# A change to a kernel

A Trainium2 kernel in raw Bass. Each change is traced through the code before it is run; then its result is given, and at the end why.

## The inputs

From the reference program:

~~~python
kernel_name = 'mk_adj_preln_d4_adj_r2_6d0a5b'
~~~

The reference program's inputs, by name, type and shape:

~~~text
x: float32 [16, 512, 128]
adj: float32 [512, 512]
L0_gnn_W1: float32 [256, 128]
L0_gnn_b1: float32 [256]
L0_gnn_g1: float32 [256]
L0_gnn_be1: float32 [256]
L0_gnn_W2: float32 [128, 256]
L0_gnn_b2: float32 [128]
L0_gnn_g2: float32 [128]
L0_gnn_be2: float32 [128]
L1_gnn_Wg0: float32 [128, 128]
L1_gnn_bg0: float32 [128]
L1_gnn_Wg1: float32 [128, 128]
L1_gnn_bg1: float32 [128]
L1_gnn_Wih: float32 [4, 512, 128]
L1_gnn_Whh: float32 [4, 512, 128]
L1_gnn_bih: float32 [4, 512]
L1_gnn_bhh: float32 [4, 512]
L2_gnn_w1_loop: float32 [128, 128]
L2_gnn_w1_neigh: float32 [128, 128]
L2_gnn_b1: float32 [128]
L2_gnn_w2_loop: float32 [128, 128]
L2_gnn_w2_neigh: float32 [128, 128]
L2_gnn_b2: float32 [128]
L3_gnn_Wc: float32 [128, 128]
L3_gnn_bc: float32 [128]
L3_gnn_g1: float32 [128]
L3_gnn_be1: float32 [128]
L3_gnn_Wq: float32 [128, 128]
L3_gnn_Wk: float32 [128, 128]
L3_gnn_Wv: float32 [128, 128]
L3_gnn_Wo: float32 [128, 128]
L3_gnn_bo: float32 [128]
L3_gnn_g2: float32 [128]
L3_gnn_be2: float32 [128]
L3_gnn_W1: float32 [128, 256]
L3_gnn_b1: float32 [256]
L3_gnn_W2: float32 [256, 128]
L3_gnn_b2: float32 [128]
L3_gnn_g3: float32 [128]
L3_gnn_be3: float32 [128]
~~~

## The kernel

This version passes the check below. Parts that the changes do not touch are left out, as marked.

~~~python
import concourse.bass as bass
from concourse import mybir
from contextlib import ExitStack
P = 128
F32 = mybir.dt.float32
F32R = mybir.dt.float32r
ALU = mybir.AluOpType
ACT = mybir.ActivationFunctionType
X_AXIS = mybir.AxisListType.X
GRAPHS, NODES, D = 16, 512, 128
NT = NODES // P
TILES = GRAPHS * NT
# ... lines 13 to 26 left out
SPLIT_WEIGHTS = ["L1_Wg1", "L2_w1_loop", "L2_w2_loop"]
T_W1, T_W2, T_WIH, T_WHH, T_BLOCKS = 0, 2, 4, 20, 36
def build(nc, d, out):
    with ExitStack() as ctx:
        def sb(name, shape, dt=F32):
            return ctx.enter_context(nc.sbuf_tensor(name, shape, dt))
        def sem(name):
            return ctx.enter_context(nc.semaphore(name))
        X = sb("X", [P, TILES, D])
        MV = sb("MV", [P, 2, NT, 2])
        RSTD = sb("RSTD", [P, TILES])
        NBIAS = sb("NBIAS", [P, TILES])
# ... lines 39 to 54 left out
        AFF = sb("AFF", [P, 8])
        until2 = ctx.enter_context(ExitStack())
        adjH = until2.enter_context(nc.sbuf_tensor("adjH", [P, NT, NODES], F32R))
        adjL = until2.enter_context(nc.sbuf_tensor("adjL", [P, NT, NODES], F32R))
        WH = until2.enter_context(nc.sbuf_tensor("WH", [P, len(SPLIT_WEIGHTS), D], F32R))
        WL = until2.enter_context(nc.sbuf_tensor("WL", [P, len(SPLIT_WEIGHTS), D], F32R))
        early = ctx.enter_context(ExitStack())
        def early_sb(name, shape, dt=F32):
            return early.enter_context(nc.sbuf_tensor(name, shape, dt))
        WT = early_sb("WT", [P, T_BLOCKS, P])
        AhatT = early_sb("AhatT", [P, NT, NODES])
        BM0 = early_sb("BM0", [P, NT, D])
        BM1 = early_sb("BM1", [P, NODES])
        GB = early_sb("GB", [P, 16])
        def col(name, j=0):
            at = COLS[name][0] + j
            return COL[:, at:at + 1]
# ... lines 72 to 75 left out
        def wsq(name):
            return WSQ[:, SQUARE_WEIGHTS.index(name), :]
# ... lines 78 to 86 left out
        ln = LayerNormSems("ln")
        def alone(eng):
            eng.sem_inc(passed, 1)
# ... lines 90 to 114 left out
        def dve_x_stats(eng, s, b, k, written=None, ahead=3):
            eng.wait_ge(x_loaded, 16)
            if written is not None:
                eng.wait_ge(written, b + ahead)
                alone(eng)
            dve_row_stats(eng, s, b, k, lambda i: X[:, 4 * b + i, :])
        def pool_x_rstd(eng, s, b, k):
            pool_rstd(eng, s, b, k, RSTD[:, bass.ds(4 * b, 4)], NBIAS[:, bass.ds(4 * b, 4)])
        def act_norm_relu(b, dst):
            for i in range(NT):
                last = a.activation(dst[:, i, :], X[:, 4 * b + i, :], ACT.Relu,
                                    bias=NBIAS[:, bass.ds(4 * b + i, 1)], scale=RSTD[:, bass.ds(4 * b + i, 1)])
            return last
# ... lines 128 to 132 left out
        def over_nodes_split(ps, high, low, mat_high, mat_low, stop=True):
            for m in range(NT):
                t.matmul(ps, low[:, m, :], mat_high[:, m, :], start=m == 0, stop=False)
                t.matmul(ps, high[:, m, :], mat_low[:, m, :], start=False, stop=False)
                last = t.matmul(ps, high[:, m, :], mat_high[:, m, :], start=False, stop=stop and m == NT - 1)
            return last
        def weights_split(ps, w_high, w_low, high, low, start=True):
            t.matmul(ps, w_low, high, start=start, stop=False)
            t.matmul(ps, w_high, low, start=False, stop=False)
            return t.matmul(ps, w_high, high, start=False, stop=True)
        def to_node_major(ps, feat, w):
            for i in range(NT):
                last = t.matmul(ps[:, i, :], feat[:, bass.ts(i, P)], w, start=True, stop=True)
            return last
        def transposes(ps, blocks):
            for i, x in enumerate(blocks):
                last = t.transpose(ps[:, i, :], x, ident[:])
            return last
        def pairs(eng, body):
            with eng.Fori(0, GRAPHS // 4 - 1) as i:
                for slot in (0, 2):
# ... lines 154 to 159 stand in the diff
                    body(2 * i + slot, slot)
        with ExitStack() as pctx:
            def psb(name, shape, dt=F32):
                return pctx.enter_context(nc.sbuf_tensor(name, shape, dt))
            adjN = psb("adjN", [P, NT, NODES])
            WR = psb("WR", [P, T_BLOCKS, P])
            VR = psb("VR", [NCOLS, P])
            S = psb("S", [P, NT, NODES])
# ... lines 168 to 176 left out
            ps4 = pctx.enter_context(nc.psum_tensor("ps4", [P, NT, NODES], F32))
# ... lines 178 to 198 left out
            with nc.Block() as block:
                @block.sync
                def _(sp):
                    sp.dma_start(adjN[:], d["adj"].rearrange("(t p) m -> p t m", p=P)).then_inc(d_adj, 16)
                    sp.dma_start(X[:], x_view).then_inc(x_loaded, 16)
                    for name in COLS:
                        at, w = COLS[name]
                        src = d[name]
                        src = src.rearrange("l (g p) -> (l g) p", p=P) if w == 16 else src.rearrange("(c p) -> c p", p=P)
# ... lines 208 to 392 left out
        with ExitStack() as pctx:
# ... lines 394 to 396 left out
            hn = psb("hn", [P, 4, NT, D])
            agg = psb("agg", [P, 2, NODES])
# ... lines 399 to 403 left out
            a_norm, a_agg, a_aggc, a_h, a_hc, a_st = (sem(f"s0_{n}") for n in ("norm", "agg", "aggc", "h", "hc", "st"))
# ... lines 405 to 429 left out
                    def body(b, slot, more):
                        if more:
                            for k in range(2):
                                act_norm_relu(b + 2 + k, hn[:, (slot + 2 + k) % 4]).then_inc(a_norm, 1)
                        for k in range(2):
                            act.wait_ge(a_agg, b + k + 1)
                            a.activation(agg[:, k, :], psg[:, k, :], ACT.Copy).then_inc(a_aggc, 1)
# ... lines 437 to 470 left out
                    def body(b, slot):
                        dve.wait_ge(a_h, b + 1)
                        for h in range(2):
                            last = v.tensor_scalar(H1[:, h, b, :], psh[:, slot, h, :], col("L0_b1", h), None, ALU.add)
                        last.then_inc(a_hc, 1)
                        dve.wait_ge(a_hc, b + 3)
                        for h in range(2):
                            last = v.bn_stats(bst[:, h, b, :], H1[:, h, b, :])
                        last.then_inc(a_st, 1)
# ... lines 480 to 487 left out
            with ExitStack() as qctx, nc.Block() as block:
                psy = qctx.enter_context(nc.psum_tensor("s0_psy", [P, 2, NODES], F32))
                @block.scalar
                def _(act):
                    def body(b, slot):
                        act.wait_ge(b_y, b + 1)
                        for h in range(2):
                            last = a.activation(hr[:, slot, h, :], H1[:, h, b, :], ACT.Relu,
                                                bias=AFF[:, 2 + h:3 + h], scale=AFF[:, h:h + 1])
                        last.then_inc(b_hr, 1)
# ... lines 498 to 501 left out
                    def body(b, slot):
                        pe.wait_ge(b_hr, b + 1)
                        pe.wait_ge(b_yc, b + 1)
                        for h in range(2):
                            last = t.matmul(psy[:, slot, :], WT[:, T_W2 + h, :], hr[:, slot, h, :], start=h == 0, stop=h == 1)
                        last.then_inc(b_y, 1)
# ... lines 508 to 511 left out
                    def body(b, slot):
                        dve.wait_ge(b_y, b + 3)
                        v.tensor_scalar(Y[:, b, :], psy[:, slot, :], col("L0_b2"), None, ALU.add).then_inc(b_yc, 1)
                        dve.wait_ge(b_yc, b + 3)
                        v.bn_stats(bst[:, 2, b, :], Y[:, b, :]).then_inc(b_st, 1)
# ... lines 517 to 524 left out
            with ExitStack() as qctx, nc.Block() as block:
                pst = qctx.enter_context(nc.psum_tensor("s0_pst", [P, 2, NT, P], F32))
                @block.scalar
                def _(act):
                    def body(b, slot):
                        act.wait_ge(c_t, b + 1)
                        a.activation(agg[:, slot, :], Y[:, b, :], ACT.Identity, bias=AFF[:, 5:6], scale=AFF[:, 4:5]).then_inc(c_aff, 1)
                    every(act, body)
                @block.tensor
                def _(pe):
                    pe.sem_inc(c_t, 2)
                    def body(b, slot):
                        pe.wait_ge(c_aff, b + 1)
                        pe.wait_ge(c_x, b + 1)
                        transposes(pst[:, slot], [agg[:, slot, i * P:(i + 1) * P] for i in range(NT)]).then_inc(c_t, 1)
                    every(pe, body)
                @block.vector
                def _(dve):
                    dve.sem_inc(c_x, 2)
                    def body(b, slot):
                        dve.wait_ge(c_t, b + 3)
                        xb = X[:, bass.ds(4 * b, 4), :]
                        v.tensor_tensor(xb, xb, pst[:, slot], ALU.add).then_inc(c_x, 1)
                        dve_x_stats(dve, ln, b, slot, c_x)
                    every(dve, body)
                @block.gpsimd
                def _(pool):
                    every(pool, lambda b, slot: pool_x_rstd(pool, ln, b, slot))
        with ExitStack() as pctx:
# ... lines 554 to 641 stand in the diff
                chunks = 4 // chunk_graphs
                if p == 1:
                    cells += [(1, c, c, 1, 0, None) for c in range(4)]
                    continue
                base = len(cells)
                for step_t in range(p):
                    for c in range(chunks):
# ... lines 649 to 665 left out
            with ExitStack() as qctx, nc.Block() as block:
                LG = qctx.enter_context(nc.sbuf_tensor("LG", [P, 2, 4, NODES], F32))
                GA = qctx.enter_context(nc.sbuf_tensor("GA", [P, 2, 4, NODES], F32))
                CC = qctx.enter_context(nc.sbuf_tensor("CC", [P, 2, NODES], F32))
                HB = qctx.enter_context(nc.sbuf_tensor("HB", [P, 2, NODES], F32))
# ... lines 671 to 684 left out
                def before(n):
                    return max(m for m in range(n) if cells[m][0:2] == cells[n][0:2])
                @block.tensor
                def _(pe):
                    def x_part(q, par, n):
# ... lines 690 to 694 left out
                        for gate in GATES[n]:
                            pe.wait_ge(l_act, GATES_GROUP * (q + 1) + bank_reader(n, gate))
                            src = HF[:, bass.ds(4 * q + b0, 1), :] if p == 1 else windows(p, LG[:, par], b0, nb, step_t)
# ... lines 698 to 724 left out
                def _(act):
                    act.sem_inc(l_act, GATES_GROUP)
                    def body(q, par):
                        for n in range(NCELL):
                            p, c, b0, nb, step_t, need = cells[n]
                            w = nb * (NODES // p)
                            for gate in GATES[n]:
                                act.wait_ge(l_gate, GATES_GROUP * q + gate_no[n][gate])
                                a.activation(GA[:, n % 2, gate, 0:w], psl[:, n % 2, gate, 0:w],
                                             ACT.Tanh if gate == 2 else ACT.Sigmoid,
                                             bias=GB[:, 4 * (p - 1) + gate:4 * (p - 1) + gate + 1]).then_inc(l_act, 1)
# ... lines 736 to 739 left out
                def _(dve):
                    dve.sem_inc(l_x, 4)
                    PRODS = sum(c[4] > 0 for c in cells)
                    def body(q, par):
                        prods = 0
                        for n in range(NCELL):
# ... lines 746 to 750 left out
                            if step_t == 0:
                                v.tensor_tensor(cc, gates[:, 0], gates[:, 2], ALU.mult).then_inc(l_c, 1)
                            else:
                                v.tensor_tensor(IG[:, 0:w], gates[:, 0], gates[:, 2], ALU.mult)
                                v.tensor_tensor(FC[:, 0:w], gates[:, 1], cc, ALU.mult).then_inc(l_prod, 1)
                                prods += 1
                                dve.wait_ge(l_prod, PRODS * q + prods)
                                v.tensor_tensor(cc, IG[:, 0:w], FC[:, 0:w], ALU.add).then_inc(l_c, 1)
                            dve.wait_ge(l_tc, NCELL * q + n + 1)
                            dst = windows(p, LG[:, par], b0, nb, step_t) if step_t == p - 1 else flat(p, HB[:, c, :], nb)
                            v.tensor_tensor(dst, flat(p, gates[:, 3], nb), flat(p, TC[:, n % 2, :], nb), ALU.mult).then_inc(l_h, 1)
                        for b in range(4):
                            dve.wait_ge(l_t, 4 * q + b + 1)
                            xb = X[:, bass.ds(16 * q + 4 * b, 4), :]
                            v.tensor_tensor(xb, xb, psl[:, 0, b, :].rearrange("p (t d) -> p t d", t=NT), ALU.add).then_inc(l_x, 1)
                        for b in range(4):
                            dve_x_stats(dve, ln, 4 * q + b, b, l_x, 5)
                    groups(dve, body)
                @block.gpsimd
                def _(pool):
# ... lines 771 to 880 stand in the diff
        until2.close()
        if LAST_STAGE >= 3:
            with ExitStack() as pctx:
                X2 = pctx.enter_context(nc.sbuf_tensor("X2", [P, TILES, D], F32))
                p_norm, p_xp, p_xpc, p_wc, p_y, p_aff, p_mul, p_add, p_max, p_x1 = (
                    sem(f"s3_{n}") for n in ("norm", "xp", "xpc", "wc", "y", "aff", "mul", "add", "max", "x1"))
                p_t, p_tc, p_q, p_qh, p_ql, p_k, p_kh, p_kl, p_v, p_vc = (
                    sem(f"s3_{n}") for n in ("t", "tc", "q", "qh", "ql", "k", "kh", "kl", "v", "vc"))
                stacked, p_keep, at_x = sem("s3_stacked"), sem("s3_keep"), sem("at_x")
                STACK = 2 * HEADS * 4 * 16
                at_s, at_m, at_e, at_t, at_pd, at_pa, at_pv, at_r, at_rb, at_rt, at_rc, at_o = (
                    sem(f"at_{n}") for n in ("s", "m", "e", "t", "pd", "pa", "pv", "r", "rb", "rt", "rc", "o"))
                q_wo, q_z, q_zz, q_aff, q_mul, q_x2 = (
                    sem(f"s3q_{n}") for n in ("wo", "z", "zz", "aff", "mul", "x2"))
                ln.next()
                ln1, ln2 = ln, LayerNormSems("ln_out")
                with ExitStack() as qctx, nc.Block() as block:
                    def qsb(name, shape, dt=F32):
                        return qctx.enter_context(nc.sbuf_tensor("s3_" + name, shape, dt))
                    hn = qsb("hn", [P, NT, D])
# ... lines 901 to 916 left out
                    oF = qsb("oF", [P, NODES])
# ... lines 918 to 923 left out
                    pst = qctx.enter_context(nc.psum_tensor("s3_pst", [P, 2, NODES], F32))
                    pso = qctx.enter_context(nc.psum_tensor("s3_pso", [P, NODES], F32))
# ... lines 926 to 948 left out
                        def convolution(c, m):
                            if m == 0:
                                pe.wait_ge(p_norm, c + 1)
                                pe.wait_ge(at_rc, c + 1)
                            last = t.matmul(ps1[:], hn[:, m, :], LT[:, m, :], start=m == 0, stop=m == NT - 1)
                            if m == NT - 1:
                                last.then_inc(p_xp, 1)
# ... lines 956 to 1088 left out
                        def normalize(c, i):
                            ins = a.activation(hn[:, i, :], X[:, 4 * c + i, :], ACT.Relu,
                                               bias=NBIAS[:, bass.ds(4 * c + i, 1)], scale=RSTD[:, bass.ds(4 * c + i, 1)])
                            if i == NT - 1:
                                ins.then_inc(p_norm, 1)
# ... lines 1094 to 1259 left out
                m_x, m_t, m_tc, m_w1, m_g, m_w2, m_z, m_zz, m_aff, m_mul, m_add, m_out = (
                    sem(f"s4_{n}") for n in ("x", "t", "tc", "w1", "g", "w2", "z", "zz", "aff", "mul", "add", "out"))
                m_st = [sem(f"s4_st{n}") for n in range(2)]
                ln.next()
                with ExitStack() as qctx, nc.Block() as block:
                    def qsb(name, shape):
                        return qctx.enter_context(nc.sbuf_tensor("s4_" + name, shape, F32))
                    xs = qsb("xs", [P, 2, NT, D])
                    xF = qsb("xF", [P, 2, NODES])
                    gF = qsb("gF", [P, 2, 2, NODES])
                    Z = qsb("Z", [P, 2, NT, D])
                    Z1 = qsb("Z1", [P, 2, NT, D])
                    O = qsb("O", [P, 2, NT, D])
                    rs = qsb("rs", [P, 2, NT])
                    nb = qsb("nb", [P, 2, NT])
                    pst = qctx.enter_context(nc.psum_tensor("s4_pst", [P, 2, NT, P], F32))
                    psh = qctx.enter_context(nc.psum_tensor("s4_psh", [P, 2, 2, NODES], F32))
                    psw = qctx.enter_context(nc.psum_tensor("s4_psw", [P, 2, NT, D], F32))
                    def steps(eng, body):
                        for t_ in range(-3, 3):
                            body(t_, t_ % 2)
                        with eng.Fori(0, (GRAPHS - 6) // 2) as i:
                            for q in range(2):
# ... lines 1283 to 1304 stand in the diff
                                for i in range(NT):
                                    last = a.activation(Z1[:, 1 - k, i, :], Z[:, 1 - k, i, :], ACT.Identity,
                                                        bias=nb[:, 1 - k, i:i + 1], scale=rs[:, 1 - k, i:i + 1])
                                last.then_inc(m_aff, 1)
                        steps(act, body)
# ... lines 1310 to 1324 stand in the diff
                                    for h in range(2):
                                        last = t.matmul(psw[:, k, i, :], gF[:, k, h, i * P:(i + 1) * P], W3B[:, h, :], start=h == 0, stop=h == 1)
                                last.then_inc(m_w2, 1)
                        steps(pe, body)
                    @block.vector
                    def _(dve):
# ... lines 1331 to 1347 stand in the diff
                                dve_row_stats(dve, ln, n, k, lambda i: Z[:, k, i, :])
                        steps(dve, body)
# ... lines 1350 to 1358 stand in the diff
                                pool.wait_ge(m_mul, n)
                                alone(pool)
                                g.tensor_tensor(Z1[:, 1 - k], Z1[:, 1 - k], row4("L3_be3"), ALU.add).then_inc(m_add, 1)
                        steps(pool, body)
                    @block.sync
                    def _(sp):
                        for slot in range(2):
                            sp.sem_inc(m_st[slot], 16)
                        o_view = out.rearrange("b (t p) d -> b p t d", p=P)
                        def body(b, slot):
                            sp.wait_ge(m_out, b + 3)
                            sp.dma_start(o_view[bass.ds(b, 1), :, :, :].rearrange("b p t d -> p (b t) d"), O[:, slot]).then_inc(m_st[slot], 16)
                        every(sp, body)
                        for slot in range(2):
                            sp.wait_ge(m_st[slot], 8 * GRAPHS + 16)
        if LAST_STAGE < 3:
            stored = sem("stored")
# ... lines 1376 to 1404 left out
~~~

## The check

Each version is built for the chip and then run in the instruction-level simulator with its race detector on. The run must end, and the outputs must be finite and agree with the reference within bounds. A version can fail by a data race, a semaphore race, a deadlock, NaN or inf, wrong values, a read of memory that it has not written, or a refusal by the build. The simulator fills memory that was never written with NaN and refuses most reads of bytes that still belong to an earlier tile.

## Change 1, to the kernel above

~~~diff
--- before.py
+++ after.py
@@ -154,6 +154,16 @@
                     body(4 * i + slot, slot, True)
             for slot in (0, 2):
                 body(GRAPHS - 4 + slot, slot, slot == 0)
+        PAIRS = GRAPHS // 2
+        def there(n, count=PAIRS):
+            return not isinstance(n, int) or 0 <= n < count
+        def skewed(eng, before, after, body):
+            for n in range(-after, before):
+                body(n)
+            with eng.Fori(before, PAIRS - after) as n:
+                body(n)
+            for n in range(PAIRS - after, PAIRS + before):
+                body(n)
         def every(eng, body):
             with eng.Fori(0, GRAPHS // 2) as i:
                 for slot in range(2):
@@ -554,88 +564,96 @@
             def psb(name, shape, dt=F32):
                 return pctx.enter_context(nc.sbuf_tensor(name, shape, dt))
             HF = psb("HF", [P, GRAPHS, NODES])
-            g_norm, g_agg, g_aggc, g_w, g_add, g_relu, g_high, g_low, g_aggl, g_h1l = (
-                sem(f"s1_{n}") for n in ("norm", "agg", "aggc", "w", "add", "relu", "high", "low", "aggl", "h1l"))
+            g_norm, g_high, g_low, g_aggl, g_h1l = (sem(f"s1_{n}") for n in ("norm", "high", "low", "aggl", "h1l"))
+            g_agg, g_aggc, g_w, g_add, g_relu = (
+                [sem(f"s1_{n}{layer}") for layer in range(2)] for n in ("agg", "aggc", "w", "add", "relu"))
             with ExitStack() as qctx, nc.Block() as block:
-                hn = qctx.enter_context(nc.sbuf_tensor("s1_hn", [P, 4, NT, D], F32))
-                hnH = qctx.enter_context(nc.sbuf_tensor("s1_hnH", [P, 2, NT, D], F32R))
-                hnL = qctx.enter_context(nc.sbuf_tensor("s1_hnL", [P, 2, NT, D], F32R))
-                agg = qctx.enter_context(nc.sbuf_tensor("s1_agg", [P, 2, NODES], F32))
-                aggH = qctx.enter_context(nc.sbuf_tensor("s1_aggH", [P, 2, NODES], F32R))
-                aggL = qctx.enter_context(nc.sbuf_tensor("s1_aggL", [P, 2, NODES], F32R))
-                pre = qctx.enter_context(nc.sbuf_tensor("s1_pre", [P, 2, 2, NODES], F32))
-                h1H = qctx.enter_context(nc.sbuf_tensor("s1_h1H", [P, 2, NT, D], F32R))
-                h1L = qctx.enter_context(nc.sbuf_tensor("s1_h1L", [P, 2, NT, D], F32R))
-                psa = qctx.enter_context(nc.psum_tensor("s1_psa", [P, 2, NODES], F32))
-                psw = qctx.enter_context(nc.psum_tensor("s1_psw", [P, 2, NODES], F32))
+                def qsb(name, shape, dt=F32):
+                    return qctx.enter_context(nc.sbuf_tensor("s1_" + name, shape, dt))
+                hn = qsb("hn", [P, 2, NT, D])
+                hnH = qsb("hnH", [P, 2, NT, D], F32R)
+                hnL = qsb("hnL", [P, 2, NT, D], F32R)
+                agg = qsb("agg", [P, 2, NODES])
+                aggH = qsb("aggH", [P, 2, NODES], F32R)
+                aggL = qsb("aggL", [P, 2, NODES], F32R)
+                pre = qsb("pre", [P, 2, 2, NODES])
+                h1H = qsb("h1H", [P, 2, NODES], F32R)
+                h1L = qsb("h1L", [P, 2, NODES], F32R)
+                psa = [qctx.enter_context(nc.psum_tensor(f"s1_psa{n}", [P, 2, NODES], F32)) for n in range(2)]
+                psw = [qctx.enter_context(nc.psum_tensor(f"s1_psw{n}", [P, 2, NODES], F32)) for n in range(2)]
+                def tiles(ap):
+                    return ap.rearrange("p (t d) -> p t d", t=NT)
                 @block.scalar
                 def _(act):
-                    for k in range(2):
-                        act_norm_relu(k, hn[:, k]).then_inc(g_norm, 1)
-                    def body(b, slot, more):
-                        if more:
-                            for k in range(2):
-                                act_norm_relu(b + 2 + k, hn[:, (slot + 2 + k) % 4]).then_inc(g_norm, 1)
-                        for layer in range(2):
-                            for k in range(2):
-                                act.wait_ge(g_agg, 2 * b + 2 * layer + k + 1)
-                                dst = agg if layer == 0 else aggH
-                                a.activation(dst[:, k, :], psa[:, k, :], ACT.Copy).then_inc(g_aggc, 1)
-                            for k in range(2):
-                                act.wait_ge(g_add, 2 * b + 2 * layer + k + 3)
-                                dst = h1H[:, k].rearrange("p t d -> p (t d)") if layer == 0 else HF[:, b + k, :]
-                                a.activation(dst, pre[:, layer, k, :], ACT.Relu).then_inc(g_relu, 1)
-                    pairs(act, body)
+                    def normalize(n):
+                        for k in range(2):
+                            act_norm_relu(2 * n + k, hn[:, k]).then_inc(g_norm, 1)
+                    def aggregate(n, layer, dst):
+                        for k in range(2):
+                            act.wait_ge(g_agg[layer], 2 * n + k + 1)
+                            a.activation(dst[:, k, :], psa[layer][:, k, :], ACT.Copy).then_inc(g_aggc[layer], 1)
+                    def body(n):
+                        if there(n + 1):
+                            aggregate(n + 1, 0, agg)
+                        if there(n + 2):
+                            normalize(n + 2)
+                        if there(n):
+                            aggregate(n, 1, aggH)
+                        for layer, m in ((0, n + 1), (1, n)):
+                            if there(m):
+                                for k in range(2):
+                                    act.wait_ge(g_add[layer], 2 * m + k + 1 + 2 * layer)
+                                    dst = h1H[:, k] if layer == 0 else HF[:, bass.ds(2 * m + k, 1), :].rearrange("p b n -> p (b n)")
+                                    a.activation(dst, pre[:, layer, k, :], ACT.Relu).then_inc(g_relu[layer], 1)
+                    skewed(act, 0, 2, body)
                 @block.tensor
                 def _(pe):
-                    def body(b, slot, more):
-                        for layer in range(2):
-                            for k in range(2):
-                                if layer == 0:
-                                    pe.wait_ge(g_low, b + k + 1)
-                                    over_nodes_split(psa[:, k, :], hnH[:, k], hnL[:, k], adjH, adjL).then_inc(g_agg, 1)
-                                else:
-                                    pe.wait_ge(g_h1l, b + k + 1)
-                                    over_nodes_split(psa[:, k, :], h1H[:, k], h1L[:, k], adjH, adjL).then_inc(g_agg, 1)
-                            for k in range(2):
-                                pe.wait_ge(g_aggc, 2 * b + 2 * layer + k + 1)
-                                pe.wait_ge(g_add, 2 * b + 2 * layer + k + 1)
-                                if layer == 0:
-                                    to_node_major(psw[:, k, :].rearrange("p (t d) -> p t d", t=NT), agg[:, k, :],
-                                                  wsq("L1_Wg0")).then_inc(g_w, 1)
-                                else:
-                                    pe.wait_ge(g_aggl, b + k + 1)
-                                    weights_split(psw[:, k, :], WH[:, 0, :], WL[:, 0, :], aggH[:, k, :], aggL[:, k, :]).then_inc(g_w, 1)
-                    pairs(pe, body)
+                    def body(n):
+                        if there(n):
+                            for k in range(2):
+                                pe.wait_ge(g_h1l, 2 * n + k + 1)
+                                over_nodes_split(psa[1][:, k, :], tiles(h1H[:, k]), tiles(h1L[:, k]), adjH, adjL).then_inc(g_agg[1], 1)
+                        if there(n + 1):
+                            for k in range(2):
+                                pe.wait_ge(g_aggc[0], 2 * n + k + 3)
+                                to_node_major(tiles(psw[0][:, k, :]), agg[:, k, :], wsq("L1_Wg0")).then_inc(g_w[0], 1)
+                        if there(n + 2):
+                            for k in range(2):
+                                pe.wait_ge(g_low, 2 * n + k + 5)
+                                over_nodes_split(psa[0][:, k, :], hnH[:, k], hnL[:, k], adjH, adjL).then_inc(g_agg[0], 1)
+                        if there(n):
+                            for k in range(2):
+                                pe.wait_ge(g_aggl, 2 * n + k + 1)
+                                pe.wait_ge(g_add[1], 2 * n + k + 1)
+                                weights_split(psw[1][:, k, :], WH[:, 0, :], WL[:, 0, :], aggH[:, k, :], aggL[:, k, :]).then_inc(g_w[1], 1)
+                    skewed(pe, 0, 2, body)
                 @block.vector
                 def _(dve):
-                    dve.sem_inc(g_add, 2)
-                    def split(b, k, slot):
-                        dve.wait_ge(g_norm, b + 1)
-                        v.tensor_copy(hnH[:, k], hn[:, slot]).then_inc(g_high, 1)
-                        dve.wait_ge(g_high, b + 1)
-                        v.tensor_tensor(hnL[:, k], hn[:, slot], hnH[:, k].bitcast(F32), ALU.subtract).then_inc(g_low, 1)
-                    for k in range(2):
-                        split(k, k, k)
-                    def body(b, slot, more):
-                        for layer in range(2):
-                            bias = BM0[:].rearrange("p t d -> p (t d)") if layer == 0 else BM1[:]
-                            if layer:
-                                for k in range(2):
-                                    dve.wait_ge(g_aggc, 2 * b + 2 + k + 1)
-                                    v.tensor_tensor(aggL[:, k, :], psa[:, k, :], aggH[:, k, :].bitcast(F32), ALU.subtract).then_inc(g_aggl, 1)
-                            for k in range(2):
-                                dve.wait_ge(g_w, 2 * b + 2 * layer + k + 1)
-                                v.tensor_tensor(pre[:, layer, k, :], psw[:, k, :], bias, ALU.add).then_inc(g_add, 1)
-                                if layer == 0:
-                                    dve.wait_ge(g_relu, 2 * b + k + 1)
-                                    v.scalar_tensor_tensor(h1L[:, k].rearrange("p t d -> p (t d)"), pre[:, 0, k, :], 0.0,
-                                                           h1H[:, k].bitcast(F32).rearrange("p t d -> p (t d)"),
-                                                           ALU.max, ALU.subtract).then_inc(g_h1l, 1)
-                            if more and layer == 0:
-                                for k in range(2):
-                                    split(b + 2 + k, k, (slot + 2 + k) % 4)
-                    pairs(dve, body)
+                    dve.sem_inc(g_add[1], 2)
+                    def body(n):
+                        if there(n + 2):
+                            for k in range(2):
+                                dve.wait_ge(g_norm, 2 * n + k + 5)
+                                v.tensor_copy(hnH[:, k], hn[:, k]).then_inc(g_high, 1)
+                                dve.wait_ge(g_high, 2 * n + k + 5)
+                                v.tensor_tensor(hnL[:, k], hn[:, k], hnH[:, k].bitcast(F32), ALU.subtract).then_inc(g_low, 1)
+                        if there(n):
+                            for k in range(2):
+                                dve.wait_ge(g_aggc[1], 2 * n + k + 1)
+                                v.tensor_tensor(aggL[:, k, :], psa[1][:, k, :], aggH[:, k, :].bitcast(F32), ALU.subtract).then_inc(g_aggl, 1)
+                        if there(n + 1):
+                            for k in range(2):
+                                dve.wait_ge(g_w[0], 2 * n + k + 3)
+                                v.tensor_tensor(tiles(pre[:, 0, k, :]), tiles(psw[0][:, k, :]), BM0[:], ALU.add).then_inc(g_add[0], 1)
+                            for k in range(2):
+                                dve.wait_ge(g_relu[0], 2 * n + k + 3)
+                                v.scalar_tensor_tensor(h1L[:, k], pre[:, 0, k, :], 0.0, h1H[:, k].bitcast(F32),
+                                                       ALU.max, ALU.subtract).then_inc(g_h1l, 1)
+                        if there(n):
+                            for k in range(2):
+                                dve.wait_ge(g_w[1], 2 * n + k + 1)
+                                v.tensor_tensor(pre[:, 1, k, :], psw[1][:, k, :], BM1[:], ALU.add).then_inc(g_add[1], 1)
+                    skewed(dve, 0, 2, body)
             cells = []
             for p in range(1, 5):
                 chunk_graphs = {1: 1, 2: 2, 3: 2, 4: 4}[p]
@@ -771,110 +789,132 @@
                     every(pool, lambda b, slot: pool_x_rstd(pool, ln, b, slot))
         early.close()
         if LAST_STAGE >= 2:
-            f_norm, f_t, f_tc, f_hh, f_hl, f_z, f_zh, f_zl, f_f, f_fc, f_h1h, f_h1l, f_o, f_oc, f_ot, f_w, f_x, f_free = (
-                sem(f"s2_{n}") for n in ("norm", "t", "tc", "hh", "hl", "z", "zh", "zl", "f", "fc", "h1h", "h1l", "o", "oc", "ot", "w", "x", "free"))
+            f_norm, f_t, f_tc, f_hh, f_hl, f_f, f_fc, f_h1h, f_h1l, f_o, f_oc, f_ot, f_xh, f_x = (
+                sem(f"s2_{n}") for n in ("norm", "t", "tc", "hh", "hl", "f", "fc", "h1h", "h1l", "o", "oc", "ot", "xh", "x"))
+            f_z, f_zh, f_zl = ([sem(f"s2_{n}{layer}") for layer in range(2)] for n in ("z", "zh", "zl"))
             ln.next()
             with ExitStack() as qctx, nc.Block() as block:
                 def qsb(name, shape, dt=F32):
                     return qctx.enter_context(nc.sbuf_tensor("s2_" + name, shape, dt))
-                hn = qsb("hn", [P, 4, NT, D])
+                hn = qsb("hn", [P, 2, NT, D])
                 hF = qsb("hF", [P, 2, NODES])
                 h1F = qsb("h1F", [P, 2, NODES])
                 hFH = qsb("hFH", [P, 2, NODES], F32R)
                 hFL = qsb("hFL", [P, 2, NODES], F32R)
                 h1FH = qsb("h1FH", [P, 2, NODES], F32R)
                 h1FL = qsb("h1FL", [P, 2, NODES], F32R)
-                zH = qsb("zH", [P, 2, NT, D], F32R)
-                zL = qsb("zL", [P, 2, NT, D], F32R)
+                zH = qsb("zH", [P, 2, 2, NT, D], F32R)
+                zL = qsb("zL", [P, 2, 2, NT, D], F32R)
                 oF = qsb("oF", [P, 2, NODES])
-                w = qsb("w", [P, 2, NT, D])
                 psa = qctx.enter_context(nc.psum_tensor("s2_psa", [P, 2, NODES], F32))
-                psz = qctx.enter_context(nc.psum_tensor("s2_psz", [P, 2, NT, D], F32))
-                pso = qctx.enter_context(nc.psum_tensor("s2_pso", [P, 2, NODES], F32))
+                psz = [qctx.enter_context(nc.psum_tensor(f"s2_psz{n}", [P, 2, NT, D], F32)) for n in range(2)]
                 pst = qctx.enter_context(nc.psum_tensor("s2_pst", [P, 2, NT, D], F32))
                 @block.scalar
                 def _(act):
-                    for k in range(2):
-                        act_norm_relu(k, hn[:, k]).then_inc(f_norm, 1)
-                    def z_high(b, layer):
+                    def z_high(n, layer):
                         for k in range(2):
-                            act.wait_ge(f_z, 2 * b + 2 * layer + k + 1)
-                            a.activation(zH[:, k], psz[:, k], ACT.Copy).then_inc(f_zh, 1)
-                    def body(b, slot, more):
-                        for k in range(2):
-                            act.wait_ge(f_t, b + k + 1)
-                            a.activation(hF[:, k, :], psa[:, k, :], ACT.Copy).then_inc(f_tc, 1)
-                        z_high(b, 0)
-                        if more:
-                            for k in range(2):
-                                act.wait_ge(f_free, b + k + 3)
-                                alone(act)
-                                act_norm_relu(b + 2 + k, hn[:, (slot + 2 + k) % 4]).then_inc(f_norm, 1)
-                        for k in range(2):
-                            act.wait_ge(f_f, b + k + 1)
-                            a.activation(h1F[:, k, :], psa[:, k, :], ACT.Relu, bias=col("L2_b1")).then_inc(f_fc, 1)
-                        z_high(b, 1)
-                        for k in range(2):
-                            act.wait_ge(f_o, b + k + 1)
-                            a.activation(oF[:, k, :], pso[:, k, :], ACT.Relu, bias=col("L2_b2")).then_inc(f_oc, 1)
-                    pairs(act, body)
+                            act.wait_ge(f_z[layer], 2 * n + k + 1)
+                            a.activation(zH[:, layer, k], psz[layer][:, k], ACT.Copy).then_inc(f_zh[layer], 1)
+                    def body(n):
+                        if there(n + 1):
+                            for k in range(2):
+                                if there(n):
+                                    act.wait_ge(f_hl, 2 * n + k + 1)
+                                act.wait_ge(f_t, 2 * n + k + 3)
+                                a.activation(hF[:, k, :], pst[:, k].rearrange("p t d -> p (t d)"), ACT.Copy).then_inc(f_tc, 1)
+                        if there(n + 2):
+                            for k in range(2):
+                                if there(n + 1):
+                                    act.wait_ge(f_xh, 2 * n + k + 3)
+                                    alone(act)
+                                act_norm_relu(2 * n + (4 + k), hn[:, k]).then_inc(f_norm, 1)
+                        if there(n):
+                            for k in range(2):
+                                act.wait_ge(f_f, 2 * n + k + 1)
+                                a.activation(h1F[:, k, :], psa[:, k, :], ACT.Relu, bias=col("L2_b1")).then_inc(f_fc, 1)
+                        if there(n + 1):
+                            z_high(n + 1, 0)
+                        if there(n):
+                            z_high(n, 1)
+                            for k in range(2):
+                                act.wait_ge(f_o, 2 * n + k + 1)
+                                a.activation(oF[:, k, :], psa[:, k, :], ACT.Relu, bias=col("L2_b2")).then_inc(f_oc, 1)
+                    act.sem_inc(f_oc, 2)
+                    skewed(act, 1, 2, body)
                 @block.tensor
                 def _(pe):
-                    def body(b, slot, more):
+                    def convolution(n, layer, parts, high, low, done):
                         for k in range(2):
-                            pe.wait_ge(f_norm, b + k + 1)
-                            transposes(psa[:, k, :].rearrange("p (t d) -> p t d", t=NT),
-                                       [hn[:, slot + k, i, :] for i in range(NT)]).then_inc(f_t, 1)
-                        for k in range(2):
-                            pe.wait_ge(f_tc, b + k + 1)
-                            to_node_major(psz[:, k], hF[:, k, :], wsq("L2_w1_neigh")).then_inc(f_z, 1)
-                        for k in range(2):
-                            pe.wait_ge(f_zl, 2 * b + k + 1)
-                            over_nodes_split(psa[:, k, :], zH[:, k], zL[:, k], adjH, adjL, stop=False)
-                            pe.wait_ge(f_hl, b + k + 1)
-                            weights_split(psa[:, k, :], WH[:, 1, :], WL[:, 1, :], hFH[:, k, :], hFL[:, k, :], start=False).then_inc(f_f, 1)
-                        for k in range(2):
-                            pe.wait_ge(f_fc, b + k + 1)
-                            to_node_major(psz[:, k], h1F[:, k, :], wsq("L2_w2_neigh")).then_inc(f_z, 1)
-                        for k in range(2):
-                            pe.wait_ge(f_zl, 2 * b + 2 + k + 1)
-                            over_nodes_split(pso[:, k, :], zH[:, k], zL[:, k], adjH, adjL, stop=False)
-                            pe.wait_ge(f_h1l, b + k + 1)
-                            weights_split(pso[:, k, :], WH[:, 2, :], WL[:, 2, :], h1FH[:, k, :], h1FL[:, k, :], start=False).then_inc(f_o, 1)
-                        for k in range(2):
-                            pe.wait_ge(f_oc, b + k + 1)
-                            pe.wait_ge(f_w, b + k + 1)
-                            transposes(pst[:, k], [oF[:, k, i * P:(i + 1) * P] for i in range(NT)]).then_inc(f_ot, 1)
-                    pairs(pe, body)
+                            pe.wait_ge(f_zl[layer], 2 * n + k + 1)
+                            if layer == 0:
+                                pe.wait_ge(f_oc, 2 * n + k + 1)
+                            over_nodes_split(psa[:, k, :], zH[:, layer, k], zL[:, layer, k], adjH, adjL, stop=False)
+                            pe.wait_ge(parts, 2 * n + k + 1)
+                            weights_split(psa[:, k, :], WH[:, 1 + layer, :], WL[:, 1 + layer, :], high[:, k, :], low[:, k, :],
+                                          start=False).then_inc(done, 1)
+                    def body(n):
+                        if there(n + 1):
+                            for k in range(2):
+                                pe.wait_ge(f_norm, 2 * n + k + 3)
+                                if there(n - 2):
+                                    pe.wait_ge(f_x, 2 * n + k - 1)
+                                transposes(pst[:, k], [hn[:, k, i, :] for i in range(NT)]).then_inc(f_t, 1)
+                        if there(n):
+                            convolution(n, 0, f_hl, hFH, hFL, f_f)
+                        if there(n + 1):
+                            for k in range(2):
+                                pe.wait_ge(f_tc, 2 * n + k + 3)
+                                to_node_major(psz[0][:, k], hF[:, k, :], wsq("L2_w1_neigh")).then_inc(f_z[0], 1)
+                        if there(n):
+                            for k in range(2):
+                                pe.wait_ge(f_fc, 2 * n + k + 1)
+                                to_node_major(psz[1][:, k], h1F[:, k, :], wsq("L2_w2_neigh")).then_inc(f_z[1], 1)
+                        if there(n - 1):
+                            for k in range(2):
+                                pe.wait_ge(f_oc, 2 * n + k + 1)
+                                transposes(pst[:, k], [oF[:, k, i * P:(i + 1) * P] for i in range(NT)]).then_inc(f_ot, 1)
+                        if there(n):
+                            convolution(n, 1, f_h1l, h1FH, h1FL, f_o)
+                    skewed(pe, 1, 2, body)
                 @block.vector
                 def _(dve):
-                    dve.sem_inc(f_w, 2)
                     dve.sem_inc(f_x, 2)
-                    dve.sem_inc(f_free, 4)
-                    def split(b, made, src, high_ok, high, low_ok, low):
+                    def split(n, made, src, high_ok, high, low_ok, low):
                         for k in range(2):
-                            dve.wait_ge(made, b + k + 1)
+                            dve.wait_ge(made, 2 * n + k + 1)
                             v.tensor_copy(high[:, k, :], src[:, k, :]).then_inc(high_ok, 1)
-                            dve.wait_ge(high_ok, b + k + 1)
+                        for k in range(2):
+                            dve.wait_ge(high_ok, 2 * n + k + 1)
                             v.tensor_tensor(low[:, k, :], src[:, k, :], high[:, k, :].bitcast(F32), ALU.subtract).then_inc(low_ok, 1)
-                    def z_low(b, layer):
+                    def z_low(n, layer):
                         for k in range(2):
-                            dve.wait_ge(f_zh, 2 * b + 2 * layer + k + 1)
-                            v.tensor_tensor(zL[:, k], psz[:, k], zH[:, k].bitcast(F32), ALU.subtract).then_inc(f_zl, 1)
-                    def body(b, slot, more):
-                        z_low(b, 0)
-                        split(b, f_tc, hF, f_hh, hFH, f_hl, hFL)
-                        z_low(b, 1)
-                        split(b, f_fc, h1F, f_h1h, h1FH, f_h1l, h1FL)
-                        for k in range(2):
-                            dve.wait_ge(f_ot, b + k + 1)
-                            v.tensor_tensor(w[:, k], pst[:, k], hn[:, slot + k], ALU.add).then_inc(f_w, 1)
-                            dve.wait_ge(f_w, b + k + 3)
-                            dve.sem_inc(f_free, 1)
-                            xb = X[:, bass.ds(4 * b + 4 * k, 4), :]
-                            v.scalar_tensor_tensor(xb, w[:, k], 0.5, xb, ALU.mult, ALU.add).then_inc(f_x, 1)
-                            dve_x_stats(dve, ln, b + k, k, f_x)
-                    pairs(dve, body)
+                            dve.wait_ge(f_zh[layer], 2 * n + k + 1)
+                            v.tensor_tensor(zL[:, layer, k], psz[layer][:, k], zH[:, layer, k].bitcast(F32), ALU.subtract).then_inc(f_zl[layer], 1)
+                    def x_of(n, k):
+                        return X[:, bass.ds(8 * n + 4 * k, 4), :]
+                    def body(n):
+                        if there(n + 1):
+                            for k in range(2):
+                                dve.wait_ge(f_norm, 2 * n + k + 3)
+                                alone(dve)
+                                xb = x_of(n + 1, k)
+                                v.scalar_tensor_tensor(xb, hn[:, k], 0.5, xb, ALU.mult, ALU.add).then_inc(f_xh, 1)
+                            z_low(n + 1, 0)
+                        if there(n):
+                            z_low(n, 1)
+                            split(n, f_fc, h1F, f_h1h, h1FH, f_h1l, h1FL)
+                        if there(n - 1):
+                            for k in range(2):
+                                dve.wait_ge(f_ot, 2 * n + k - 1)
+                                dve.wait_ge(f_xh, 2 * n + k - 1)
+                                alone(dve)
+                                xb = x_of(n - 1, k)
+                                v.scalar_tensor_tensor(xb, pst[:, k], 0.5, xb, ALU.mult, ALU.add).then_inc(f_x, 1)
+                            for k in range(2):
+                                dve_x_stats(dve, ln, 2 * n + (k - 2), k, f_x)
+                        if there(n + 1):
+                            split(n + 1, f_tc, hF, f_hh, hFH, f_hl, hFL)
+                    skewed(dve, 1, 2, body)
                 @block.gpsimd
                 def _(pool):
                     every(pool, lambda b, slot: pool_x_rstd(pool, ln, b, slot))
@@ -1283,22 +1323,20 @@
                                 body(2 * i + (3 + q), (3 + q) % 2)
                         for t_ in range(GRAPHS - 3, GRAPHS + 3):
                             body(t_, t_ % 2)
-                    def there(c):
-                        return not isinstance(c, int) or 0 <= c < GRAPHS
                     @block.scalar
                     def _(act):
                         def body(n, k):
-                            if there(n + 2):
+                            if there(n + 2, GRAPHS):
                                 act.wait_ge(m_t, n + 3)
                                 a.activation(xF[:, k, :], pst[:, k].rearrange("p t d -> p (t d)"), ACT.Copy).then_inc(m_tc, 1)
-                            if there(n + 3):
+                            if there(n + 3, GRAPHS):
                                 a.activation(xs[:, 1 - k], X2[:, bass.ds(4 * (n + 3), 4), :], ACT.Copy).then_inc(m_x, 1)
-                            if there(n + 1):
+                            if there(n + 1, GRAPHS):
                                 act.wait_ge(m_w1, n + 2)
                                 for h in range(2):
                                     last = a.activation(gF[:, 1 - k, h, :], psh[:, 1 - k, h, :], ACT.Gelu, bias=col("L3_b1", h))
                                 last.then_inc(m_g, 1)
-                            if there(n - 1):
+                            if there(n - 1, GRAPHS):
                                 act.wait_ge(ln.bias, ln.base + n)
                                 act.wait_ge(m_out, n)
                                 alone(act)
@@ -1310,15 +1348,15 @@
                     @block.tensor
                     def _(pe):
                         def body(n, k):
-                            if there(n + 2):
+                            if there(n + 2, GRAPHS):
                                 pe.wait_ge(m_x, n + 3)
                                 transposes(pst[:, k], [xs[:, k, i, :] for i in range(NT)]).then_inc(m_t, 1)
-                            if there(n + 1):
+                            if there(n + 1, GRAPHS):
                                 pe.wait_ge(m_tc, n + 2)
                                 for h in range(2):
                                     last = t.matmul(psh[:, 1 - k, h, :], W3A[:, h * P:(h + 1) * P], xF[:, 1 - k, :], start=True, stop=True)
                                 last.then_inc(m_w1, 1)
-                            if there(n):
+                            if there(n, GRAPHS):
                                 pe.wait_ge(m_g, n + 1)
                                 pe.wait_ge(m_z, n + 1)
                                 for i in range(NT):
@@ -1331,17 +1369,17 @@
                         dve.sem_inc(m_z, 2)
                         dve.sem_inc(m_out, 2)
                         def body(n, k):
-                            if there(n):
-                                if there(n - 2):
+                            if there(n, GRAPHS):
+                                if there(n - 2, GRAPHS):
                                     dve.wait_ge(m_aff, n - 1)
                                     alone(dve)
                                 dve.wait_ge(m_w2, n + 1)
                                 v.tensor_tensor(Z[:, k], psw[:, k], row4("L3_b2"), ALU.add).then_inc(m_z, 1)
-                            if there(n - 3):
+                            if there(n - 3, GRAPHS):
                                 dve.wait_ge(m_add, n - 2)
                                 dve.wait_ge(m_st[1 - k], 8 * (n - 3) + (16 if k else 8))
                                 v.tensor_tensor(O[:, 1 - k], Z1[:, 1 - k], X[:, bass.ds(4 * (n - 3), 4), :], ALU.add).then_inc(m_out, 1)
-                            if there(n):
+                            if there(n, GRAPHS):
                                 dve.wait_ge(m_z, n + 3)
                                 v.tensor_tensor(Z[:, k], Z[:, k], X2[:, bass.ds(4 * n, 4), :], ALU.add).then_inc(m_zz, 1)
                                 dve.wait_ge(m_zz, n + 1)
@@ -1350,9 +1388,9 @@
                     @block.gpsimd
                     def _(pool):
                         def body(n, k):
-                            if there(n):
+                            if there(n, GRAPHS):
                                 pool_rstd(pool, ln, n, k, rs[:, k, :], nb[:, k, :])
-                            if there(n - 1):
+                            if there(n - 1, GRAPHS):
                                 pool.wait_ge(m_aff, n)
                                 alone(pool)
                                 g.tensor_tensor(Z1[:, 1 - k], Z1[:, 1 - k], row4("L3_g3"), ALU.mult).then_inc(m_mul, 1)
~~~

### Trace

1. The diff by hunk.
 - Helpers: `PAIRS` = 8, `there`, and `skewed`. With (0, 2), `skewed` runs n = -2..-1, Fori 0..5, then 6, 7. With (1, 2) it runs -2..0, Fori 1..5, then 6, 7, 8.
 - Stage 1: `hn` falls from four slots to two. `psa` and `psw` become one tensor per layer, and `g_agg, g_aggc, g_w, g_add, g_relu` one semaphore per layer. ScalarE, TensorE and VectorE are skewed over pairs.
 - Stage 2: `hn` goes to two slots. `w`, `pso`, `f_w` and `f_free` are removed. `zH`, `zL`, `psz` and `f_z*` are split by layer, `psa` serves both layers, and `pst` takes both the hn and the oF transposes. `f_xh` is new.
 - Stage 4: `there(..., GRAPHS)` only, because the helper moved.

2. Space. Stage 1 PSUM is 2×2 + 2×2 = 8 banks. Stage 2 is `psa` 2 + `psz` 4 + `pst` 2 = 8. In SBUF, stage 1 loses 4 KiB per partition. Stage 2 loses 4 (`hn`) and 4 (`w`) and gains 8 (`zH`, `zL`), so net zero. The Trainium skill gives eight 2 KiB banks per partition, so both stages fit.

3. Stage 1 `hn`: may `normalize(n + 2)` overwrite pair n+1 before it is split? It follows `aggregate(n + 1, 0, agg)`, which waits `g_agg[0]` up to 2n+4. TensorE reached that count after `pe.wait_ge(g_low, ...)` for pair n+1, hence after both VectorE reads of `hn`. The same chain through `g_norm` frees `hnH` and `hnL`. Ordered. At n = -2 and -1 there is no predecessor.

4. Stage 1 layer 0. `psa[0]` for n+2 follows the waits on `g_aggc[0]` 2n+3 and 2n+4 in the same body. `psw[0]` for n+1 follows `g_h1l` of pair n, which VectorE raises after reading `psw[0]` of pair n. `h1H` for n+1 is written after `g_add[0]` 2n+3+k, which needs `g_w[0]` of n+1, issued on TensorE after pair n's reads of `h1H` and `h1L`; matmuls complete in program order per the Trainium skill. `agg` for n+1 comes after `g_add[0]` of pair n, waited in the previous ScalarE body.

5. Stage 1 layer 1. `g_add[1]` starts at 2; TensorE waits 2n+k+1, which is pair n-1's add, and ScalarE waits 2n+k+3, pair n's. `aggH` for n waits `g_agg[1]` of n, issued after `weights_split` of n-1. `psa[1]` for n follows `g_aggl` of n-1. `pre[1]` for n follows `g_relu[0]` of n+1 (or `g_aggc[1]` of n), issued on ScalarE's FIFO after the relu of n-1. Each read has an earlier producer.

6. Stage 1 deadlock, body n: ScalarE aggregates n+1 from TensorE's body n-1, normalizes, then aggregates layer 1 after TensorE's first block. TensorE's `weights_split` needs VectorE's `aggL`, which needs `split(n+2)` and that aggregate. No cycle. For n = 6 and 7, `there(8)` and `there(9)` drop producer and consumer together.

7. Stage 2 loop. The Fori begins at n = 1, where `there(n - 2)` is true for a register: `f_x` ≥ k+1, and `dve.sem_inc(f_x, 2)` meets it. `hn` for n+2 waits `f_xh` 2n+k+3 and, just before, `f_t` for the same pair. `psa` in `convolution(n, 0)` waits `f_oc` 2n+k+1, which with the seed of 2 is pair n-1's oF read; layer 1 follows `f_fc` of n. `oF` for n follows `f_o` of n, after the oF transposes of n-1.

8. Stage 2 splits. `hF` for n+1 waits `f_hl` of n, and ScalarE has already seen `f_z[0]` of n. `hFH` for n+1 is written after VectorE waited `f_fc` of n, so after `f_f` of n. `zH` layers follow `f_z[layer]`, issued after the previous convolution of that layer. `dve_x_stats` waits `f_x` ≥ b+3, the right count. The unseen body of `dve_row_stats` runs on VectorE only.

9. Stage 2 `pst`, middle trip n = 4. TensorE waits `f_x` ≥ 7+k, i.e. 2 + 2·2 + k + 1, pair 2's read, then transposes hn of pair 5. It waits `f_tc` 11+k (ScalarE's read of pair 5), then transposes oF of pair 3 into `pst`. Both earlier readers are closed.

10. Stage 2 `pst`, the tail. The `f_x` wait stands inside `if there(n + 1)`; is it lost at n = 7 and 8? Body 7: `there(8)` is false, so no `f_x` wait. The oF transposes of pair 6 overwrite pair 5's, which VectorE reads in its body 6. But `convolution(7, 0)` comes first and waits `f_hl` 15 and 16; VectorE raises those in `split(n + 1, f_tc, ...)` at the end of body 6, after its `pst` reads of pair 5. Body 7 is ordered by that.

11. Body 8: `there(9)` and `there(8)` are false, so only the block under `there(n - 1)` runs: `pe.wait_ge(f_oc, 2 * n + k + 1)`, i.e. 17 and 18, then `transposes(pst[:, k], [oF...])` for pair 7. The bytes of `pst[:, k]` still hold pair 6, read by VectorE's body 7 in `v.scalar_tensor_tensor(xb, pst[:, k], 0.5, xb, ...)`, which raises `f_x` to 15+k.
 Does `f_oc` 17 imply that read? It comes from ScalarE after `f_o` of pair 7, from `convolution(7, 1)`, which waited `f_zl[1]` and `f_h1l` of pair 7. VectorE's body 7 runs `z_low(7, 1)`, `split(7, f_fc, ...)`, and only then the `pst` read. Both counts are raised before the read.
 `split(8, ...)`, which closed the previous body, is skipped. ScalarE's body 7 waits `f_f`, `f_z[1]`, `f_o`; none is `f_x`. TensorE's body is fully printed, so no hidden wait stands between.

12. So in the last trip a TensorE write of `pst` banks 0 and 1 and a VectorE read of the same banks have no ordering path. A convolution of fifteen matmuls usually separates them in time, but that is duration, not order. The Trainium skill's PSUM page asks for a semaphore guard by bank × quadrant, and engines synchronize only through semaphores.

13. Stage 4: every call passes GRAPHS, so the bounds equal the removed helper's.

14. Weighing. No deadlock, legality or count fault appeared, and values would come out right if the timing holds. The one fault is the unguarded last oF transposes into `pst` against VectorE's read of pair 6. A detector that follows semaphore order should report it as a data race; the remaining doubt is whether it judges by actual overlap.

Verdict before the run: it fails with a data race (chance of passing: 14 in 100).

### Result

The version failed with a data race.

~~~text
PsumBankConflict: PSUM bank conflict (core 0): PE WRITE(s2_pst) and the earlier DVE READ(s2_pst) both use PSUM bank 6, partitions 0-31, and nothing orders them: the earlier instruction is DVE instruction #1137 and engine PE is only synchronized with DVE instructions through #1136.
Prior Instruction I-5799 : DVE TensorScalarPtr out=[dt.float32@X_set+6144:[[8192, 128], [1, 512]]] in=[dt.float32@s2_pst_set:[[1024, 128], [1, 512]], 0.5, dt.float32@X_set+6144:[[8192, 128], [1, 512]]] op0=AluOpType.mult reverse0=False op1=AluOpType.add reverse1=False apply_transpose=False is_tensor_scalar_addr=False is_scalar_tensor_tensor=True is_tensor_tensor_scan=False negate_second_output=False  update:S[s2_x]++1
Current Instruction I-5461 :  PE Matmult wait:S[s2_oc]>=17 out=[dt.float32@s2_pst_set:[[1024, 128], [1, 128]]] in=[dt.float32@ident_set:[[128, 128], [1, 128]], dt.float32@s2_oF_set:[[1024, 128], [1, 128]]] start_tensor_calc=True stop_tensor_calc=True is_transpose=True tile_size=(128, 128) tile_position=(0, 0) 
~~~

## Trying a fix

Step 11 found it: the PE write with `s2_oc` >= 17 is body 8, k = 0, and X offset 6144 is graph 12, the DVE read of pair 6. Bank 6 is `pst[:, 0]`. The oF transposes need their own `f_x` wait, since `there(n + 1)` drops the earlier one.

~~~diff
--- before.py
+++ after.py
@@ -873,4 +873,5 @@
                             for k in range(2):
                                 pe.wait_ge(f_oc, 2 * n + k + 1)
+                                pe.wait_ge(f_x, 2 * n + k - 1)
                                 transposes(pst[:, k], [oF[:, k, i * P:(i + 1) * P] for i in range(NT)]).then_inc(f_ot, 1)
                         if there(n):
~~~

In body 8 the waits are 15 and 16, the seed of 2 plus the reads through pair 6. VectorE raises them in body 7, which needs only `f_ot` 13 and 14 from TensorE's body 7, so no cycle forms. At n = 1 the seed meets 1 and 2; bodies 1 to 6 repeat an earlier wait. The remaining risk is a second fault in stage 2's tail or beyond; the printed chains show none. Chance of passing: 91 in 100.

The patched version passed the check.

The run confirms that the added wait closes the reported conflict and that no deadlock follows; the patched version was not run on a chip. It cures the fault: bodies 1 to 7 were already ordered, so only body 8 gains order. It gives up body 8's unguarded overlap. VectorE's `pst` block before `split(n, f_fc, ...)` would also order it, untried.

The forecast's "needs only `f_ot` 13 and 14" is false: VectorE's body 7 also needs `f_zh[1]` and `f_fc`, which rest on TensorE's body 7 too. What they rest on stands before the oF transposes in that body, so the forecast that no cycle forms still holds.

## Why change 1 failed

The deciding rule is step 12's: guard PSUM by bank × quadrant. Here the two accesses share even their bytes. Before the change `pst` took the oF transposes alone, and TensorE waited for `f_w`, which VectorE raised with its read of `pst`; that wait stood under no `there` condition.

A chip has no more order than the code gives; an overlap there raises `PSUM_COLLISION`, mostly with wrong reads. After `f_h1l` 16, just three matmuls of `weights_split` for k = 1 must still run on TensorE before body 8's transposes into `pst[:, 0]`.

The trace in hindsight. Steps 10 to 12 decided it: body 7 is closed by `split` at the end of body 6, and body 8 has no such closure.

A sentence of step 3 is false: that `hn` has no predecessor at n = -2 and -1. At n = -1 `normalize(1)` overwrites pair 0 in the same two slots; `aggregate(0, 0, agg)`, earlier in that body, orders it by the chain that step 3 gives, so the verdict did not suffer. Step 12's fifteen matmuls (twelve plus three) are the right count for one graph `k` of a convolution, but the twelve can run before the wait on `f_h1l`, so they need not separate the two accesses.

The result settles the doubt in step 14: the checker judges by synchronization. The pass of the patched version supports the closures of steps 3 to 9 in the simulator. For `dve_row_stats`, whose body is not printed, step 8 and the forecast of no cycle in the fix rest on left-out lines. No second fault was named.

To carry over. When a skewed pipeline shares one buffer between two producers and the wait for its reader sits under one producer's guard, trace each trip where that guard is false, and check what still orders the other producer's write.
